# A change to a kernel

A Trainium2 kernel in raw Bass. Each change is traced through the code before it is run; then its result is given, and at the end why.

## The inputs

From the reference program:

~~~python
kernel_name = 'mk_gnn_preln_d2_gnn_r8_20d13c'
~~~

The reference program's inputs, by name, type and shape:

~~~text
x: float32 [1250, 512]
src: int32 [20000]
dst: int32 [20000]
L0_gnn_norm1_g: float32 [512]
L0_gnn_norm1_b: float32 [512]
L0_gnn_norm2_g: float32 [512]
L0_gnn_norm2_b: float32 [512]
L0_gnn_W_conv: float32 [512, 512]
L0_gnn_b_conv: float32 [512]
L0_gnn_Wq: float32 [512, 512]
L0_gnn_Wk: float32 [512, 512]
L0_gnn_Wv: float32 [512, 512]
L0_gnn_Wo: float32 [512, 512]
L0_gnn_proj: float32 [256, 64]
L1_gnn_eps: float32 []
L1_gnn_W1: float32 [512, 1024]
L1_gnn_b1: float32 [1024]
L1_gnn_g1: float32 [1024]
L1_gnn_be1: float32 [1024]
L1_gnn_W2: float32 [1024, 512]
L1_gnn_b2: float32 [512]
L1_gnn_g2: float32 [512]
L1_gnn_be2: float32 [512]
~~~

## The kernel

This version passes the check below. Parts that the changes do not touch are left out, as marked.

~~~python
from contextlib import ExitStack
import concourse.bass as bass
from concourse import mybir
F32 = mybir.dt.float32
F32R = mybir.dt.float32r
F16 = mybir.dt.float16
F8 = mybir.dt.float8e4
I32 = mybir.dt.int32
U8 = mybir.dt.uint8
ALU = mybir.AluOpType
ACT = mybir.ActivationFunctionType
AX = mybir.AxisListType
P = 128
KIB = 1024
N, D, HID, E = 1250, 512, 1024, 20000
HEADS, DH, M, MAXN = 8, 64, 256, 256
LN_EPS = BN_EPS = 1e-5
KEPS = 1e-6
T = 10
L = N // T
FB = D // P
HB = HID // P
CH = 125
NCH = E // CH
G = 8
Q = 4
W = 50
NW = N // W
CODES = T * W
BIG = 16
COLS = [(0, 418), (418, 416), (834, 416)]
NC = len(COLS)
PIECE = 2 * L
WIN_SHIFT, WIN_MUL = 16, 1311
TILE_SHIFT, TILE_MUL = 17, 1049
assert all(d * WIN_MUL >> WIN_SHIFT == d // W and d * TILE_MUL >> TILE_SHIFT == d // L for d in range(N))
assert NCH == 160 and L * T == N and W * NW == N and CODES <= 512 and BIG * CH <= 2048
PARAMS = [("n1g", FB), ("n1b", FB), ("n2g", FB), ("n2b", FB), ("bc", FB),
          ("b1", HB), ("g1", HB), ("be1", HB), ("b2", FB), ("g2", FB), ("be2", FB)]
NPAR = sum(n for _, n in PARAMS)
# ... lines 41 to 43 left out
SLOTS = [s.split() for s in (
# ... lines 45 to 47 left out
STATS_AT = 6
ATT = [name for slot in SLOTS for name in slot]
assert len(SLOTS) >= NW
def conv_order():
    out = [("A", f, 0) for f in range(FB)]
    for c in range(NC):
        if c + 1 < NC:
            out += [("A", f, c + 1) for f in range(FB)]
        out += [("C", f, c) for f in range(FB)]
    return out
CONV = conv_order()
A1_FIRST = [(f, c) for f in (0, 1) for c in range(NC)]
A1_REST = [(f, c) for c in range(NC) for f in (2, 3)]
def plan_banks():
    place, used = {}, [0] * 8
    def take(name, bank):
        place[name] = (bank, used[bank])
        used[bank] += 1
    take("codes", 2)
    take("ranges", 3)
    take("rowranges", 4)
    for n, name in enumerate(ATT):
        take(name, 2 + n % 6)
    for n, (kind, f, c) in enumerate(CONV):
        take(f"{kind}{f}{c}", n % 8)
    for n, (f, c) in enumerate(A1_FIRST):
        take(f"B{f}{c}", n)
    for i in range(T):
        take(f"x{i}", 6)
        take(f"g{i}", 7)
    for n, (f, c) in enumerate(A1_REST):
        take(f"B{f}{c}", n)
    n = 6
    for b in range(HB):
        for c in range(NC):
            take(f"Z{b}{c}", n % 8)
            n += 1
    n = 0
    for f in range(FB):
        for c in range(NC):
            take(f"U{f}{c}", n % 6)
            n += 1
        for j in range(3):
            take(f"out{f}{j}", 6 + (3 * f + j) % 2)
    return place
PLACE = plan_banks()
W1_AT = (4, 8)
OUT_TILES = [(0, 4), (4, 8), (8, 10)]
class Own:
    def __init__(self, eng, sem):
        self.eng, self.sem, self.n = eng, sem, 0
    def mark(self, ins):
        self.n += 1
        ins.then_inc(self.sem, 1)
        return self.n
    def after(self, n):
        self.eng.wait_ge(self.sem, n)
    def step(self, ins):
        self.after(self.mark(ins))
def gnn_kernel(nc, x, src, dst, params, eps, w_conv, wq, wk, wv, wo, proj, w1, w2, out):
    with ExitStack() as ctx:
        sems = {}
        def sem(name):
            if name not in sems:
                sems[name] = ctx.enter_context(nc.semaphore(name))
            return sems[name]
        def place(name, shape, dt, kib):
            pad = nc.sbuf_tensor(name + "_at", [P, int(kib * KIB)], U8)
            pad.__enter__()
            it = nc.sbuf_tensor(name, shape, dt)
            t = it.__enter__()
            it.__exit__(None, None, None)
            pad.__exit__(None, None, None)
            return t
# ... lines 122 to 148 left out
        bn_s = place("bn_s", [P, HB], F32, 87.09375)
        bn_t = place("bn_t", [P, HB], F32, 87.125)
# ... lines 151 to 161 left out
        AT = place("AT", [L, T, N], F16, 8)
# ... lines 163 to 167 left out
        S = place("S", [CH, P, NCH + G], F16, 88)
# ... lines 169 to 192 left out
        agg_lo = place("agg_lo", [P, FB, N], F32R, 107.5625)
        tmpr = place("tmpr", [P, 2, COLS[0][1]], F32, 127.25)
        aggf = place("aggf", [P, 4, COLS[0][1]], F32, 130.75)
        rdb = place("rdb", [P, N], F32, 138)
        indb = place("indb", [P, N], F32, 143)
        wc_hi = place("wc_hi", [P, FB, D], F32R, 182.25)
        wc_lo = place("wc_lo", [P, FB, D], F32R, 190.25)
        x1 = place("x1", [L, T, D], F32, 154)
        w1_hi = place("w1_hi", [P, FB, HID], F32R, 138)
        w1_lo = place("w1_lo", [P, FB, HID], F32R, 174)
        w1_s = place("w1_s", [P, 2, HID], F32, 190)
        hring1 = place("hring1", [L, 3, D], F32, 198.25)
        a_hi = place("a_hi", [P, HB, N], F32R, 8)
        a_lo = place("a_lo", [P, HB, N], F32R, 47.125)
        zr = place("zr", [P, 2, N], F32, 127.25)
        w20_s = place("w20_s", [P, HB, P], F32, 190)
        w20_hi = place("w20_hi", [P, HB, P], F32R, 194)
        w20_lo = place("w20_lo", [P, HB, P], F32R, 198)
        w2_s = place("w2_s", [P, HB, 3 * P], F32, 88)
        w2_hi = place("w2_hi", [P, HB, 3 * P], F32R, 100)
        w2_lo = place("w2_lo", [P, HB, 3 * P], F32R, 112)
        ur = place("ur", [P, 2, N], F32, 138)
        orr = place("orr", [P, 2, N], F32, 174)
        banks = [ctx.enter_context(nc.psum_tensor(f"bank{i}", [P, 512], F32)) for i in range(8)]
        full = [sem(f"full{i}") for i in range(8)]
        free = [sem(f"free{i}") for i in range(8)]
        def open_group(eng, name):
            bank, turn = PLACE[name]
            if turn:
                eng.wait_ge(free[bank], turn)
            return banks[bank]
        def close_group(ins, name):
            ins.then_inc(full[PLACE[name][0]], 1)
        def read_group(eng, name):
            bank, turn = PLACE[name]
            eng.wait_ge(full[bank], turn + 1)
            return banks[bank]
        def free_group(ins, name):
            ins.then_inc(free[PLACE[name][0]], 1)
        def pcol(name, k=0, n=1):
            return par[:, PAR0[name] + k:PAR0[name] + k + n]
        x_t = x.rearrange("(t l) d -> t l d", l=L)
        out_t = out.rearrange("(t l) d -> l t d", l=L)
        dst_t, src_t = (a.rearrange("(c e) -> c e", e=CH) for a in (dst, src))
        def w_t(w):
            return w.rearrange("(k p) n -> p k n", p=P)
        NCONST = 14
        block = ctx.enter_context(nc.Block())
        @block.sync
        def _(sp):
            for a, d in enumerate((dst_t, src_t)):
                sp.dma_start(edge[:, a, 0, :], d[0:P, :]).then_inc(sem("d_edge"), 16)
            sp.wait_ge(sem("s_epad"), 1)
            for a, d in enumerate((dst_t, src_t)):
                sp.dma_start(edge[0:NCH - P, a, 1, :], d[P:NCH, :]).then_inc(sem("d_edge"), 16)
            for i in range(4):
                sp.dma_start(xring[:, i % 4, :], x_t[i]).then_inc(sem(f"d_x{i % 4}"), 16)
            sp.dma_start(wA[:], w_t(wv)).then_inc(sem("d_wA"), 16)
            sp.dma_start(wB[:], w_t(wk)).then_inc(sem("d_wB"), 16)
            for i in range(4, T):
                sp.wait_ge(sem("s_hh"), i - 3)
                sp.dma_start(xring[:, i % 4, :], x_t[i]).then_inc(sem(f"d_x{i % 4}"), 16)
            sp.wait_ge(full[PLACE["V1"][0]], PLACE["V1"][1] + 1)
            sp.dma_start(wA[:], w_t(wq)).then_inc(sem("d_wA"), 16)
            sp.wait_ge(full[PLACE["K1"][0]], PLACE["K1"][1] + 1)
            sp.dma_start(wB[:], w_t(wo)).then_inc(sem("d_wB"), 16)
            sp.wait_ge(full[PLACE["Q1"][0]], PLACE["Q1"][1] + 1)
            sp.dma_start(wA[:], w_t(w_conv)).then_inc(sem("d_wA"), 16)
            sp.wait_ge(full[PLACE["WO1"][0]], PLACE["WO1"][1] + 1)
            sp.wait_ge(sem("s_wc"), 1)
            for half in range(2):
                sp.dma_start(x1[:, 5 * half:5 * half + 5, :],
                             x_t[5 * half:5 * half + 5].rearrange("t l d -> l t d")).then_inc(sem(f"d_x1{half}"), 16)
            sp.wait_ge(full[PLACE["C32"][0]], PLACE["C32"][1] + 1)
            sp.dma_start(w1_s[:], w_t(w1)[:, 0:2, :]).then_inc(sem("d_w1"), 16)
            sp.wait_ge(sem("s_w1"), 1)
            sp.dma_start(w1_s[:], w_t(w1)[:, 2:4, :]).then_inc(sem("d_w1"), 16)
            sp.wait_ge(sem("s_w1"), 2)
            sp.dma_start(w20_s[:], w_t(w2)[:, :, 0:P]).then_inc(sem("d_w20"), 16)
            sp.wait_ge(full[PLACE["Z72"][0]], PLACE["Z72"][1] + 1)
            sp.dma_start(w2_s[:], w_t(w2)[:, :, P:]).then_inc(sem("d_w2"), 16)
            for f in range(FB - 1):
                sp.wait_ge(sem("s_out"), 3 * (f + 1))
                sp.dma_start(out_t[:, :, f * P:(f + 1) * P], x1[:, :, f * P:(f + 1) * P])\
                  .then_inc(sem("d_out"), 16)
            for j, (t0, t1) in enumerate(OUT_TILES):
                sp.wait_ge(sem("s_out"), 3 * (FB - 1) + j + 1)
                sp.dma_start(out_t[:, t0:t1, (FB - 1) * P:], x1[:, t0:t1, (FB - 1) * P:]).then_inc(sem("d_out"), 16)
            sp.wait_ge(sem("d_out"), 16 * (FB - 1 + len(OUT_TILES)))
        @block.gpsimd
        def _(pool):
            own = Own(pool, sem("own_pool"))
            pool.memset(edge[:, :, 1, :], 0).then_inc(sem("s_epad"), 1)
            c = sem("s_const")
            own.step(pool.memset(ident[:], 0.0))
            pool.affine_select(out=ident[:], in_=ident[:], compare_op=ALU.not_equal, fill=1.0, base=0,
                               pattern=[[-1, P]], channel_multiplier=1).then_inc(c, 1)
# ... lines 290 to 316 left out
            def inverse_root(dst_ap, var, tmp, width):
                own.step(pool.tensor_scalar(tmp, var, LN_EPS, None, ALU.add))
                own.step(pool.tensor_tensor(dst_ap, tmp, minus_half[0:var.shape[0], 0:width], ALU.pow))
            def row_scales(i, n, done):
                s, b, tmp = ln_s[:, i:i + n], ln_b[:, i:i + n], ln_tmp[:, 0, i:i + n]
                inverse_root(s, mv_row[:, i:i + n, 1], tmp, n)
                own.step(pool.tensor_tensor(ln_tmp[:, 1, i:i + n], mv_row[:, i:i + n, 0], s, ALU.mult))
                pool.tensor_scalar(b, ln_tmp[:, 1, i:i + n], -1.0, None, ALU.mult).then_inc(done, 1)
            def batch_scales(k, n, g, b, done):
                s, t = bn_s[:, k:k + n], bn_t[:, k:k + n]
                inverse_root(bn_tmp[:, 1, k:k + n], mv_f[:, k:k + n, 1], bn_tmp[:, 0, k:k + n], n)
                own.step(pool.tensor_tensor(s, bn_tmp[:, 1, k:k + n], g, ALU.mult))
                own.step(pool.tensor_tensor(bn_tmp[:, 0, k:k + n], mv_f[:, k:k + n, 0], s, ALU.mult))
                pool.tensor_tensor(t, b, bn_tmp[:, 0, k:k + n], ALU.subtract).then_inc(done, 1)
            def low_rows(i, rows, h_done, base):
                pool.wait_ge(sem(h_done), base + i + 1)
                pool.tensor_tensor(hl[:, i, :], rows[:, i % 3, :], hh[:, i, :], ALU.subtract)\
                    .then_inc(sem("s_hl"), 1)
# ... lines 335 to 360 left out
            pool.wait_ge(sem("s_wch"), 1)
            pool.tensor_tensor(wc_lo[:], wA[:], wc_hi[:].bitcast(F32), ALU.subtract).then_inc(sem("s_wc"), 1)
            n = 0
            for kind, f, ci in CONV:
                if kind == "A":
                    c0, w = COLS[ci]
                    pool.wait_ge(sem("s_agh"), n + 1)
                    pool.tensor_tensor(agg_lo[:, f, c0:c0 + w], aggf[:, n % 4, 0:w],
                                       agg_hi[:, f, c0:c0 + w].bitcast(F32), ALU.subtract)\
                        .then_inc(sem("s_agl"), 1)
                    n += 1
            pool.wait_ge(sem("s_mv2"), 1)
            batch_scales(0, FB, pcol("n2g", 0, FB), pcol("n2b", 0, FB), sem("s_bn2"))
            def add_rows(i):
                pool.wait_ge(sem("s_hb"), i + 1)
                pool.wait_ge(sem("s_hhb"), i + 1)
                pool.tensor_tensor(x1[:, i, :], x1[:, i, :], hring1[:, i % 3, :], ALU.add).then_inc(sem("s_x1h"), 1)
            for i in range(T):
                pool.wait_ge(sem("s_mvb"), i + 1)
# ... lines 380 to 384 left out
            def low_agg1(order):
                nonlocal n
                for f, ci in order:
                    c0, w = COLS[ci]
                    pool.wait_ge(sem("s_agh1"), n + 1)
                    pool.tensor_tensor(agg_lo[:, f, c0:c0 + w], aggf[:, n % 4, 0:w],
                                       agg_hi[:, f, c0:c0 + w].bitcast(F32), ALU.subtract)\
                        .then_inc(sem("s_agl1"), 1)
                    n += 1
            low_agg1(A1_FIRST)
            low_agg1(A1_REST)
            def low_z(b):
                pool.wait_ge(sem("s_ah"), b + 1)
                pool.tensor_tensor(a_lo[:, b, :], zr[:, b % 2, :], a_hi[:, b, :].bitcast(F32), ALU.subtract)\
                    .then_inc(sem("s_al"), 1)
            for b in range(HB):
                pool.wait_ge(sem("s_mvz"), b + 1)
                batch_scales(b, 1, pcol("g1", b), pcol("be1", b), sem("s_bnz"))
                low_z(b)
                if b == 1:
                    pool.wait_ge(sem("s_w2h"), 1)
                    pool.tensor_tensor(w20_lo[:], w20_s[:], w20_hi[:].bitcast(F32), ALU.subtract)\
                        .then_inc(sem("s_w2"), 1)
            pool.wait_ge(sem("s_w2h"), 2)
            pool.tensor_tensor(w2_lo[:], w2_s[:], w2_hi[:].bitcast(F32), ALU.subtract).then_inc(sem("s_w2"), 1)
            for f in range(FB):
                pool.wait_ge(sem("s_mvu"), f + 1)
                batch_scales(f, 1, pcol("g2", f), pcol("be2", f), sem("s_bnu"))
        @block.scalar
        def _(act):
            def copy(o, i, scale=1.0):
                return act.activation(o, i, ACT.Copy, scale=scale)
            def rows_T(i):
                ps = read_group(act, f"hT{i}")
                free_group(copy(hT[:, :, i * L:(i + 1) * L],
                                ps[:, 0:FB * L].rearrange("p (f l) -> p f l", f=FB)), f"hT{i}")
            def rows(i):
                act.wait_ge(sem(f"d_x{i % 4}"), 16 * (i // 4 + 1))
                act.wait_ge(sem("s_rs"), i // 2 + 1)
                if i >= 3:
                    act.wait_ge(sem("s_hl"), i - 2)
                    act.wait_ge(full[PLACE[f"hT{i - 3}"][0]], PLACE[f"hT{i - 3}"][1] + 1)
                act.activation(hring[:, i % 3, :], xring[:, i % 4, :], ACT.Relu,
                               bias=ln_b[:, i:i + 1], scale=ln_s[:, i:i + 1]).then_inc(sem("s_h"), 1)
                act.activation(hh[:, i, :], xring[:, i % 4, :], ACT.Relu,
                               bias=ln_b[:, i:i + 1], scale=ln_s[:, i:i + 1]).then_inc(sem("s_hh"), 1)
            SCALE = float(DH) ** -0.25
            def attention(name):
                if name[:2] == "hT":
                    rows_T(int(name[2]))
                elif name == "PT":
                    ps = read_group(act, name)
                    copy(projT[:], ps[:, 0:M])
                    free_group(copy(par[:], ps[:, M:M + NPAR]), name)
                elif name[0] == "V":
                    nt = int(name[1])
                    act.wait_ge(sem("s_vones"), 1)
                    ps = read_group(act, name)
                    free_group(copy(vaug[:, nt, :, 0:DH], ps[:].rearrange("p (h d) -> p h d", h=HEADS)), name)
                elif name in ("Q0", "Q1", "K0", "K1"):
                    a, f = "QK".index(name[0]), 2 * int(name[1])
                    ps = read_group(act, name)[:].rearrange("p (f n) -> p f n", f=2)
                    copy(tqk[:, a, f:f + 2, :], ps, SCALE).then_inc(sem("s_tqk"), 1)
                    free_group(act.activation(sq[:, a, f:f + 2, :], ps, ACT.Square, scale=SCALE), name)
                elif name in ("UK3", "UK7"):
                    h0 = 0 if name == "UK3" else 4
                    act.wait_ge(sem("s_nbk"), 1 + h0 // 4)
                    if h0:
                        act.wait_ge(full[PLACE["KV1"][0]], PLACE["KV1"][1] + 1)
                    else:
                        act.wait_ge(sem("s_hl"), T)
# ... lines 456 to 460 left out
                elif name[:2] == "UQ":
                    h = int(name[2])
                    act.wait_ge(sem("s_nbq"), h + 1)
                    if h >= 2:
                        act.wait_ge(full[PLACE[f"QT{h - 2}"][0]], PLACE[f"QT{h - 2}"][1] + 1)
                    ps = read_group(act, name)
                    act.activation(qf[:, h % 2, 0, :], ps[:, 0:M], ACT.Exp, bias=nbq[:, h, 0:1])
# ... lines 468 to 473 left out
                elif name[:2] == "QT":
                    h = int(name[2])
                    if h >= 2:
                        o = f"O{(h - 2) // 2}"
                        act.wait_ge(full[PLACE[o][0]], PLACE[o][1] + 1)
                    ps = read_group(act, name)
                    free_group(copy(qfT[:, h % 2], ps[:].rearrange("p (m n) -> p m n", m=2)), name)
# ... lines 481 to 495 left out
            act.wait_ge(sem("d_wA"), 48)
            act.wait_ge(full[PLACE["O3"][0]], PLACE["O3"][1] + 1)
            copy(wc_hi[:], wA[:]).then_inc(sem("s_wch"), 1)
            n = 0
            for kind, f, ci in CONV:
                if kind == "A":
                    c0, w = COLS[ci]
                    act.wait_ge(sem("s_agf"), n + 1)
                    copy(agg_hi[:, f, c0:c0 + w], aggf[:, n % 4, 0:w]).then_inc(sem("s_agh"), 1)
                    n += 1
            act.wait_ge(sem("s_bn2"), 1)
            for j in range(N // PIECE):
                for f in (0, 1):
                    y = hT[:, f, j * PIECE:(j + 1) * PIECE]
                    act.activation(y, y, ACT.Identity, bias=bn_t[:, f:f + 1], scale=bn_s[:, f:f + 1])\
                       .then_inc(sem("s_yna"), 1)
            def rows_T1(i):
                ps = read_group(act, f"g{i}")
                free_group(copy(hT[:, :, i * L:(i + 1) * L],
                                ps[:, 0:FB * L].rearrange("p (f l) -> p f l", f=FB))
                           , f"g{i}")
            for i in range(T):
                act.wait_ge(sem("s_rsb"), i + 1)
                if i >= 3:
                    act.wait_ge(sem("s_x1h"), i - 2)
                    act.wait_ge(sem("s_hlb"), i - 2)
                    act.wait_ge(full[7], PLACE[f"g{i - 3}"][1] + 1)
                act.activation(hring1[:, i % 3, :], x1[:, i, :], ACT.Relu,
                               bias=ln_b[:, i:i + 1], scale=ln_s[:, i:i + 1]).then_inc(sem("s_hb"), 1)
                act.activation(hh[:, i, :], x1[:, i, :], ACT.Relu,
                               bias=ln_b[:, i:i + 1], scale=ln_s[:, i:i + 1]).then_inc(sem("s_hhb"), 1)
                if i:
                    rows_T1(i - 1)
                if i in W1_AT:
                    half = W1_AT.index(i)
                    act.wait_ge(sem("d_w1"), 16 * (half + 1))
                    copy(w1_hi[:, 2 * half:2 * half + 2, :], w1_s[:]).then_inc(sem("s_w1h"), 1)
            rows_T1(T - 1)
            n = 0
            def high_agg1(order):
                nonlocal n
                for f, ci in order:
                    c0, w = COLS[ci]
                    act.wait_ge(sem("s_agf1"), n + 1)
                    copy(agg_hi[:, f, c0:c0 + w], aggf[:, n % 4, 0:w]).then_inc(sem("s_agh1"), 1)
                    n += 1
            high_agg1(A1_FIRST)
            high_agg1(A1_REST)
            def z_out(b, ci):
                c0, w = COLS[ci]
                if ci == 0 and b >= 2:
                    act.wait_ge(sem("s_al"), b - 1)
                ps = read_group(act, f"Z{b}{ci}")
                ins = act.activation(zr[:, b % 2, c0:c0 + w], ps[:, 0:w], ACT.Identity, bias=pcol("b1", b))
                free_group(ins, f"Z{b}{ci}")
            def z_norm(b):
                act.wait_ge(sem("s_bnz"), b + 1)
                act.activation(zr[:, b % 2, :], zr[:, b % 2, :], ACT.Relu,
                               bias=bn_t[:, b:b + 1], scale=bn_s[:, b:b + 1]).then_inc(sem("s_a"), 1)
            for b in range(HB):
                z_out(b, 0)
                if b:
                    z_norm(b - 1)
                z_out(b, 1)
                z_out(b, 2)
                if b == 1:
                    act.wait_ge(sem("d_w20"), 16)
                    copy(w20_hi[:], w20_s[:]).then_inc(sem("s_w2h"), 1)
            z_norm(HB - 1)
            act.wait_ge(sem("d_w2"), 16)
            copy(w2_hi[:], w2_s[:]).then_inc(sem("s_w2h"), 1)
            def u_out(f, ci):
                c0, w = COLS[ci]
                ps = read_group(act, f"U{f}{ci}")
                ins = act.activation(ur[:, f % 2, c0:c0 + w], ps[:, 0:w], ACT.Identity, bias=pcol("b2", f))
                free_group(ins, f"U{f}{ci}")
            def u_norm(f):
                act.wait_ge(sem("s_bnu"), f + 1)
                if f >= 2:
                    act.wait_ge(full[PLACE[f"out{f - 2}2"][0]], PLACE[f"out{f - 2}2"][1] + 1)
                for t0, t1 in OUT_TILES:
                    act.activation(orr[:, f % 2, t0 * L:t1 * L], ur[:, f % 2, t0 * L:t1 * L], ACT.Relu,
                                   bias=bn_t[:, f:f + 1], scale=bn_s[:, f:f + 1]).then_inc(sem("s_o"), 1)
            for f in range(FB):
                u_out(f, 0)
                if f:
                    u_norm(f - 1)
                u_out(f, 1)
                u_out(f, 2)
            u_norm(FB - 1)
        @block.vector
        def _(dve):
            own = Own(dve, sem("own_dve"))
            dve.wait_ge(sem("d_edge"), 64)
            own.mark(dve.tensor_scalar(quo[:, 0], edge[:, 0], float(WIN_MUL), None, ALU.mult))
            own.step(dve.tensor_scalar(quo[:, 1], edge[:, 1], float(TILE_MUL), None, ALU.mult))
            own.mark(dve.tensor_scalar(quo[:, 0], quo[:, 0], WIN_SHIFT, None, ALU.logical_shift_right))
            own.step(dve.tensor_scalar(quo[:, 1], quo[:, 1], TILE_SHIFT, None, ALU.logical_shift_right))
            own.mark(dve.scalar_tensor_tensor(code_r[:, 0], quo[:, 0], float(CODES - W), edge[:, 0], ALU.mult, ALU.add))
            own.mark(dve.scalar_tensor_tensor(code_r[:, 2], quo[:, 1], float(-L), edge[:, 1], ALU.mult, ALU.add))
            own.mark(dve.tensor_reduce(wm[:, 0, :], quo[:, 0], AX.X, ALU.min))
            own.step(dve.tensor_reduce(wm[:, 1, :], quo[:, 0], AX.X, ALU.max))
            dve.scalar_tensor_tensor(code_r[:, 1], quo[:, 1], float(W), code_r[:, 0], ALU.mult, ALU.add)\
               .then_inc(sem("s_prep"), 1)
            dve.wait_ge(sem("s_const"), NCONST)
# ... lines 601 to 604 left out
            ps = read_group(dve, "ranges")
            own.step(dve.tensor_scalar(sel[:, 0, :], ps[0:NW, 0:NCH], win_of_lane[:, 0:1], None, ALU.is_le))
            ins = dve.scalar_tensor_tensor(sel[:, 1, :], ps[0:NW, NCH:2 * NCH], win_of_lane[:, 0:1],
                                           sel[:, 0, :], ALU.is_ge, ALU.mult)
            free_group(ins, "ranges")
            dve.wait_ge(free[PLACE["ranges"][0]], PLACE["ranges"][1] + 1)
            own.step(dve.tensor_tensor(sel[:, 0, :], sel[:, 1, :], chunk_down[:], ALU.mult))
            own.step(dve.tensor_tensor(sel[:, 1, :], sel[:, 1, :], chunk_up[:], ALU.mult))
            dve.tensor_reduce(red[:], sel[:], AX.X, ALU.max).then_inc(sem("s_red"), 1)
            def row_stats(i):
                dve.wait_ge(sem(f"d_x{i % 4}"), 16 * (i // 4 + 1))
                own.step(dve.bn_stats(st_row[:, i % 2, :], xring[:, i % 4, :]))
                ins = dve.bn_aggr(mv_row[:, i, :], st_row[:, i % 2, :])
                if i % 2:
                    ins.then_inc(sem("s_mv"), 1)
# ... lines 620 to 622 left out
            row = ps[0:1, 0:2 * NW].rearrange("p (a t) -> p a t", a=2)
            own.step(dve.tensor_scalar(rng_f[:, 0, :], row[:, 0, :], -1.0, float(NCH), ALU.mult, ALU.add))
            own.step(dve.tensor_scalar(rng_f[:, 1, :], rng_f[:, 0, :], float(NCH - 1), None, ALU.min))
            own.step(dve.scalar_tensor_tensor(rng_f[:, 2, :], rng_f[:, 1, :], 1.0, row[:, 1, :], ALU.add, ALU.max))
            own.mark(dve.tensor_copy(ranges[:, :, 0], rng_f[:, 1, :]))
            own.mark(dve.tensor_copy(ranges[:, :, 1], rng_f[:, 2, :]))
            own.step(dve.tensor_tensor(rng_f[:, 3, :], rng_f[:, 2, :], rng_f[:, 1, :], ALU.subtract))
            ins = dve.tensor_reduce(most[:], rng_f[:, 3, :], AX.X, ALU.max)
            free_group(ins, "rowranges")
            own.step(dve.tensor_reduce(most_f[:], rng_f[:, 3, :], AX.X, ALU.max))
            def attention(name):
# ... lines 634 to 651 left out
                elif name[:2] == "UQ":
# ... lines 653 to 655 left out
                    dve.scalar_tensor_tensor(nbq[:, h, :], diag[:, 0, h, :], -1.0, qmax[:, h, :],
                                             ALU.mult, ALU.subtract).then_inc(sem("s_nbq"), 1)
                elif name[0] == "O":
                    g = int(name[1])
# ... lines 660 to 668 left out
                elif name[0] == "D":
                    c0, w = COLS[int(name[1])]
                    if name == "D0":
                        dve.wait_ge(full[PLACE["UQ7"][0]], PLACE["UQ7"][1] + 1)
                    ps = read_group(dve, name)
                    own.mark(dve.tensor_scalar(indb[:, c0:c0 + w], ps[:, 0:w], 1.0, None, ALU.min))
# ... lines 675 to 691 left out
            def feature_stats(f, ci, ap, stat_block=None):
                return dve.bn_stats(st_f[:, stat_block if stat_block is not None else f, ci, :], ap)
# ... lines 694 to 765 left out
            def finish_agg():
                f, ci, k, mark = pend.pop(0)
                c0, w = COLS[ci]
                own.after(mark)
                if k >= 4:
                    dve.wait_ge(sem("s_agl"), k - 3)
                dve.scalar_tensor_tensor(aggf[:, k % 4, 0:w], indb[:, c0:c0 + w], bn_t[:, f:f + 1],
                                         tmpr[:, k % 2, 0:w], ALU.mult, ALU.add).then_inc(sem("s_agf"), 1)
            for kind, f, ci in CONV:
                c0, w = COLS[ci]
                name = f"{kind}{f}{ci}"
                if kind == "A":
                    ps = read_group(dve, name)
                    if n >= 2:
                        dve.wait_ge(sem("s_agf"), n - 1)
                    mark = own.mark(dve.scalar_tensor_tensor(tmpr[:, n % 2, 0:w], ps[:, 0:w], bn_s[:, f:f + 1],
                                                             rdb[:, c0:c0 + w], ALU.mult, ALU.mult))
                    pend.append((f, ci, n, mark))
                    n += 1
                    finish_agg()
                    dve.sem_inc(free[PLACE[name][0]], 1)
                else:
                    ps = read_group(dve, name)
                    ins = dve.scalar_tensor_tensor(hT[:, f, c0:c0 + w], ps[:, 0:w], neg_bc[:, f:f + 1],
# ... lines 790 to 799 left out
            for j in range(N // PIECE):
                for f in (2, 3):
                    y = hT[:, f, j * PIECE:(j + 1) * PIECE]
                    dve.tensor_scalar(y, y, bn_s[:, f:f + 1], bn_t[:, f:f + 1], ALU.mult, ALU.add)\
                       .then_inc(sem("s_ynd"), 1)
            def low_rows(i):
                dve.wait_ge(sem("s_hb"), i + 1)
                dve.wait_ge(sem("s_hhb"), i + 1)
                dve.tensor_tensor(hl[:, i, :], hring1[:, i % 3, :], hh[:, i, :], ALU.subtract)\
                   .then_inc(sem("s_hlb"), 1)
            dve.wait_ge(sem("d_par"), 64)
            own.mark(dve.tensor_scalar(eps1[:], eps_col[:], 1.0, None, ALU.add))
            for i in range(T):
                if i % 5 == 0:
                    dve.wait_ge(sem(f"d_x1{i // 5}"), 16)
                ps = read_group(dve, f"x{i}")
                ins = dve.tensor_tensor(x1[:, i, :], ps[0:L, :], x1[:, i, :], ALU.add)
                free_group(ins, f"x{i}")
                dve.wait_ge(free[6], PLACE[f"x{i}"][1] + 1)
                own.step(dve.bn_stats(st_row[:, i % 2, :], x1[:, i, :]))
                dve.bn_aggr(mv_row[:, i, :], st_row[:, i % 2, :]).then_inc(sem("s_mvb"), 1)
                if i >= 2:
                    low_rows(i - 2)
                if i in W1_AT:
                    half = W1_AT.index(i)
                    dve.wait_ge(sem("s_w1h"), half + 1)
                    dve.tensor_tensor(w1_lo[:, 2 * half:2 * half + 2, :], w1_s[:],
                                      w1_hi[:, 2 * half:2 * half + 2, :].bitcast(F32), ALU.subtract)\
                       .then_inc(sem("s_w1"), 1)
            low_rows(T - 2)
            low_rows(T - 1)
            own.after(own.n)
            for k, (f, ci) in enumerate(A1_FIRST + A1_REST):
                c0, w = COLS[ci]
                if k == 0:
                    dve.wait_ge(free[7], PLACE["g9"][1] + 1)
                ps = read_group(dve, f"B{f}{ci}")
                if k >= 4:
                    dve.wait_ge(sem("s_agl1"), k - 3)
                ins = dve.scalar_tensor_tensor(aggf[:, k % 4, 0:w], hT[:, f, c0:c0 + w], eps1[:, 0:1],
                                               ps[:, 0:w], ALU.mult, ALU.add).then_inc(sem("s_agf1"), 1)
                dve.wait_ge(sem("s_agf1"), k + 1)
                dve.sem_inc(free[PLACE[f"B{f}{ci}"][0]], 1)
            def z_stats(b, ci):
                c0, w = COLS[ci]
                bank, turn = PLACE[f"Z{b}{ci}"]
                dve.wait_ge(free[bank], turn + 1)
                own.mark(feature_stats(b, ci, zr[:, b % 2, c0:c0 + w]))
            def z_high(b):
                dve.wait_ge(sem("s_a"), b + 1)
                dve.tensor_copy(a_hi[:, b, :], zr[:, b % 2, :]).then_inc(sem("s_ah"), 1)
            for b in range(HB):
                z_stats(b, 0)
                if b:
                    z_high(b - 1)
                z_stats(b, 1)
                z_stats(b, 2)
                own.after(own.n)
                dve.bn_aggr(mv_f[:, b, :], st_f[:, b].rearrange("p c s -> p (c s)")).then_inc(sem("s_mvz"), 1)
            z_high(HB - 1)
            dve.wait_ge(sem("s_x1h"), T)
            def out_add(f):
                for j, (t0, t1) in enumerate(OUT_TILES):
                    ps = read_group(dve, f"out{f}{j}")
                    o = x1[:, t0:t1, f * P:(f + 1) * P]
                    ins = dve.tensor_tensor(o, ps[0:L, 0:(t1 - t0) * P].rearrange("p (t d) -> p t d", d=P), o, ALU.add)
                    own.step(ins)
                    dve.sem_inc(free[PLACE[f"out{f}{j}"][0]], 1)
                    dve.sem_inc(sem("s_out"), 1)
            for f in range(FB):
                for ci in range(NC):
                    c0, w = COLS[ci]
                    bank, turn = PLACE[f"U{f}{ci}"]
                    dve.wait_ge(free[bank], turn + 1)
                    own.mark(feature_stats(f, ci, ur[:, f % 2, c0:c0 + w]))
                    if f and ci == 1:
                        out_add(f - 1)
                own.after(own.n)
                dve.bn_aggr(mv_f[:, f, :], st_f[:, f].rearrange("p c s -> p (c s)")).then_inc(sem("s_mvu"), 1)
            out_add(FB - 1)
        @block.tensor
        def _(pe):
            def mm(o, l, r, start, stop):
                return pe.matmul(o, l, r, start=start, stop=stop, skip_group_check=True)
            pe.wait_ge(sem("s_const"), NCONST)
            pe.wait_ge(sem("s_prep"), 1)
            rest = NCH - P
            ps = open_group(pe, "codes")
            for a, k in enumerate((1, 2)):
                pe.transpose(ps[0:CH, a * NCH:a * NCH + P], code_r[:, k, 0, :], ident[:])
                ins = pe.transpose(ps[0:CH, a * NCH + P:(a + 1) * NCH], code_r[0:rest, k, 1, :],
                                   ident[0:rest, 0:rest])
            close_group(ins, "codes")
            ps = open_group(pe, "ranges")
            for a in range(2):
# ... lines 895 to 903 left out
            def turn_rows(i, rows, h_done, name):
                pe.wait_ge(sem(h_done), i + 1)
                ps = open_group(pe, name)
                for f in range(FB):
                    ins = pe.transpose(ps[:, f * L:(f + 1) * L], rows[:, i % 3, f * P:(f + 1) * P], ident[0:L, 0:L])
                close_group(ins, name)
            hT_ready = [False]
            def released(name):
                bank, turn = PLACE[name]
                pe.wait_ge(free[bank], turn + 1)
# ... lines 914 to 1060 left out
            pe.wait_ge(sem("s_hl"), T)
            def split3(ps, w, wts, acts, ks):
                (w_hi, w_lo), (x_hi, x_lo) = wts, acts
                n = 0
                for k in ks:
                    for a, b in ((w_hi, x_hi), (w_hi, x_lo), (w_lo, x_hi)):
                        ins = mm(ps[:, 0:w], a(k), b(k), n == 0, n == 3 * len(ks) - 1)
                        n += 1
                return ins
            def aggregate(kind, blocks, ci):
                c0, w = COLS[ci]
                groups = []
                for f in blocks:
                    ps, fs = open_group(pe, f"{kind}{f}{ci}"), slice(f * P, (f + 1) * P)
                    groups.append((ps[:, 0:w],
                                   [(h[:, k, fs], AT[:, k, c0:c0 + w]) for k in range(T) for h in (hh, hl)],
                                   [(h[:, k, fs], ATlo[:, k, c0:c0 + w]) for k in range(T) for h in (hh, hl)]))
                for f, ins in zip(blocks, accumulate(groups)):
                    close_group(ins, f"{kind}{f}{ci}")
# ... lines 1080 to 1094 left out
            def agg1_rows(k):
                pe.wait_ge(sem("s_hlb"), k + 1)
                for f, ci in first:
                    c0, w = COLS[ci]
                    name = f"B{f}{ci}"
                    ps = open_group(pe, name) if k == 0 else banks[PLACE[name][0]]
                    fs = slice(f * P, (f + 1) * P)
                    mm(ps[:, 0:w], hh[:, k, fs], AT[:, k, c0:c0 + w], k == 0, False)
                    ins = mm(ps[:, 0:w], hl[:, k, fs], AT[:, k, c0:c0 + w], False, k == T - 1)
                    if k == T - 1:
                        close_group(ins, name)
            def agg1_extra():
                with pe.If_lt(big_r, most_r):
                    for f, ci in first:
                        c0, w = COLS[ci]
                        fs = slice(f * P, (f + 1) * P)
                        for k in range(T - 1):
                            for h in (hh, hl):
                                mm(banks[PLACE[f"B{f}{ci}"][0]][:, 0:w], h[:, k, fs], ATlo[:, k, c0:c0 + w], False, False)
                pe.end_ifs()
            def agg1_extra_last():
                pe.wait_ge(sem("s_hlb"), T)
                with pe.If_lt(big_r, most_r):
                    for f, ci in first:
                        c0, w = COLS[ci]
                        fs = slice(f * P, (f + 1) * P)
                        for h in (hh, hl):
                            mm(banks[PLACE[f"B{f}{ci}"][0]][:, 0:w], h[:, T - 1, fs], ATlo[:, T - 1, c0:c0 + w],
                               False, False)
                pe.end_ifs()
# ... lines 1125 to 1143 left out
            pe.wait_ge(sem("s_w1"), 2)
            for b in range(HB):
                for ci in range(NC):
                    c0, w = COLS[ci]
                    if b == 0:
                        pe.wait_ge(sem("s_agl1"), len(A1_FIRST) + 2 * (ci + 1))
                    ps = open_group(pe, f"Z{b}{ci}")
                    bs = slice(b * P, (b + 1) * P)
                    ins = split3(ps, w, (lambda k: w1_hi[:, k, bs], lambda k: w1_lo[:, k, bs]),
                                 (lambda k: agg_hi[:, k, c0:c0 + w], lambda k: agg_lo[:, k, c0:c0 + w]), range(FB))
                    close_group(ins, f"Z{b}{ci}")
            def out_rows(f):
                for j, (t0, t1) in enumerate(OUT_TILES):
                    pe.wait_ge(sem("s_o"), 3 * f + j + 1)
                    ps = open_group(pe, f"out{f}{j}")
                    for i in range(t0, t1):
                        ins = pe.transpose(ps[0:L, (i - t0) * P:(i - t0 + 1) * P],
                                           orr[:, f % 2, i * L:(i + 1) * L], ident[:])
                    close_group(ins, f"out{f}{j}")
            for f in range(FB):
                pe.wait_ge(sem("s_w2"), 1 if f == 0 else 2)
                if f == 0:
                    for k in range(HB):
                        pe.wait_ge(sem("s_al"), k + 1)
                        for ci in range(NC):
                            c0, w = COLS[ci]
                            ps = open_group(pe, f"U{f}{ci}") if k == 0 else banks[PLACE[f"U{f}{ci}"][0]]
                            for n, (a, b) in enumerate(((w20_hi, a_hi), (w20_hi, a_lo), (w20_lo, a_hi))):
                                ins = mm(ps[:, 0:w], a[:, k, :], b[:, k, c0:c0 + w], k == n == 0, k == HB - 1 and n == 2)
                            if k == HB - 1:
                                close_group(ins, f"U{f}{ci}")
                    continue
                fs = slice((f - 1) * P, f * P)
                for ci in range(NC):
                    c0, w = COLS[ci]
                    ps = open_group(pe, f"U{f}{ci}")
                    ins = split3(ps, w, (lambda k: w2_hi[:, k, fs], lambda k: w2_lo[:, k, fs]),
                                 (lambda k: a_hi[:, k, c0:c0 + w], lambda k: a_lo[:, k, c0:c0 + w]), range(HB))
                    close_group(ins, f"U{f}{ci}")
                    if ci == 1:
                        out_rows(f - 1)
            out_rows(FB - 1)
def kernel(**inputs):
    import numpy as _np
    import concourse.bacc as _bacc
    from concourse import mybir as _mybir
    from concourse.bass_utils import run_bass_kernel_spmd as _run
    def get(name):
        return _np.ascontiguousarray(inputs[name])
    p0, p1 = "L0_gnn_", "L1_gnn_"
    names = [p0 + "norm1_g", p0 + "norm1_b", p0 + "norm2_g", p0 + "norm2_b", p0 + "b_conv",
             p1 + "b1", p1 + "g1", p1 + "be1", p1 + "b2", p1 + "g2", p1 + "be2"]
    arrays = {
# ... lines 1197 to 1199 left out
        "w_conv": get(p0 + "W_conv"), "wq": get(p0 + "Wq"), "wk": get(p0 + "Wk"), "wv": get(p0 + "Wv"),
        "wo": get(p0 + "Wo"), "proj": get(p0 + "proj"), "w1": get(p1 + "W1"), "w2": get(p1 + "W2"),
    }
    nc = _bacc.Bacc("TRN2", target_bir_lowering=False, num_devices=1)
    args = {k: nc.dram_tensor(k, a.shape, _mybir.dt.from_np(a.dtype), kind="ExternalInput").ap()
            for k, a in arrays.items()}
    o = nc.dram_tensor("out", (N, D), _mybir.dt.float32, kind="ExternalOutput").ap()
# ... lines 1207 to 1210 left out
~~~

## The check

Each version is built for the chip and then run in the instruction-level simulator with its race detector on. The run must end, and the outputs must be finite and agree with the reference within bounds. A version can fail by a data race, a semaphore race, a deadlock, NaN or inf, wrong values, a read of memory that it has not written, or a refusal by the build. The simulator fills memory that was never written with NaN and refuses most reads of bytes that still belong to an earlier tile.

## Change 1, to the kernel above

~~~diff
--- before.py
+++ after.py
@@ -91,7 +91,7 @@
             take(f"out{f}{j}", 6 + (3 * f + j) % 2)
     return place
 PLACE = plan_banks()
-W1_AT = (4, 8)
+W1_AT = (3, 7)
 OUT_TILES = [(0, 4), (4, 8), (8, 10)]
 class Own:
     def __init__(self, eng, sem):
@@ -205,12 +205,10 @@
         a_hi = place("a_hi", [P, HB, N], F32R, 8)
         a_lo = place("a_lo", [P, HB, N], F32R, 47.125)
         zr = place("zr", [P, 2, N], F32, 127.25)
-        w20_s = place("w20_s", [P, HB, P], F32, 190)
-        w20_hi = place("w20_hi", [P, HB, P], F32R, 194)
-        w20_lo = place("w20_lo", [P, HB, P], F32R, 198)
-        w2_s = place("w2_s", [P, HB, 3 * P], F32, 88)
-        w2_hi = place("w2_hi", [P, HB, 3 * P], F32R, 100)
-        w2_lo = place("w2_lo", [P, HB, 3 * P], F32R, 112)
+        w2_s, w2_hi, w2_lo = ([place(f"w2_{kind}{f}", [P, HB, P], F32 if kind == "s" else F32R, at)
+                               for f, at in enumerate(ats)]
+                              for kind, ats in (("s", (190, 202, 96, 108)), ("hi", (194, 88, 100, 112)),
+                                                ("lo", (198, 92, 104, 116))))
         ur = place("ur", [P, 2, N], F32, 138)
         orr = place("orr", [P, 2, N], F32, 174)
         banks = [ctx.enter_context(nc.psum_tensor(f"bank{i}", [P, 512], F32)) for i in range(8)]
@@ -268,9 +266,12 @@
             sp.wait_ge(sem("s_w1"), 1)
             sp.dma_start(w1_s[:], w_t(w1)[:, 2:4, :]).then_inc(sem("d_w1"), 16)
             sp.wait_ge(sem("s_w1"), 2)
-            sp.dma_start(w20_s[:], w_t(w2)[:, :, 0:P]).then_inc(sem("d_w20"), 16)
-            sp.wait_ge(full[PLACE["Z72"][0]], PLACE["Z72"][1] + 1)
-            sp.dma_start(w2_s[:], w_t(w2)[:, :, P:]).then_inc(sem("d_w2"), 16)
+            for f in range(FB):
+                if f == 1:
+                    sp.wait_ge(sem("s_x1h"), T)
+                if f == 2:
+                    sp.wait_ge(full[PLACE["Z72"][0]], PLACE["Z72"][1] + 1)
+                sp.dma_start(w2_s[f][:], w_t(w2)[:, :, f * P:(f + 1) * P]).then_inc(sem(f"d_w2{f}"), 16)
             for f in range(FB - 1):
                 sp.wait_ge(sem("s_out"), 3 * (f + 1))
                 sp.dma_start(out_t[:, :, f * P:(f + 1) * P], x1[:, :, f * P:(f + 1) * P])\
@@ -400,13 +401,8 @@
             for b in range(HB):
                 pool.wait_ge(sem("s_mvz"), b + 1)
                 batch_scales(b, 1, pcol("g1", b), pcol("be1", b), sem("s_bnz"))
-                low_z(b)
-                if b == 1:
-                    pool.wait_ge(sem("s_w2h"), 1)
-                    pool.tensor_tensor(w20_lo[:], w20_s[:], w20_hi[:].bitcast(F32), ALU.subtract)\
-                        .then_inc(sem("s_w2"), 1)
-            pool.wait_ge(sem("s_w2h"), 2)
-            pool.tensor_tensor(w2_lo[:], w2_s[:], w2_hi[:].bitcast(F32), ALU.subtract).then_inc(sem("s_w2"), 1)
+                if b < HB - 1:
+                    low_z(b)
             for f in range(FB):
                 pool.wait_ge(sem("s_mvu"), f + 1)
                 batch_scales(f, 1, pcol("g2", f), pcol("be2", f), sem("s_bnu"))
@@ -550,8 +546,15 @@
                 free_group(ins, f"Z{b}{ci}")
             def z_norm(b):
                 act.wait_ge(sem("s_bnz"), b + 1)
-                act.activation(zr[:, b % 2, :], zr[:, b % 2, :], ACT.Relu,
-                               bias=bn_t[:, b:b + 1], scale=bn_s[:, b:b + 1]).then_inc(sem("s_a"), 1)
+                for c0, w in [(0, N)] if b < HB - 1 else COLS:
+                    z = zr[:, b % 2, c0:c0 + w]
+                    act.activation(z, z, ACT.Relu, bias=bn_t[:, b:b + 1], scale=bn_s[:, b:b + 1])\
+                       .then_inc(sem("s_a"), 1)
+            def w2_high(f):
+                act.wait_ge(sem(f"d_w2{f}"), 16)
+                if f == 1:
+                    act.wait_ge(full[PLACE["Z72"][0]], PLACE["Z72"][1] + 1)
+                copy(w2_hi[f][:], w2_s[f][:]).then_inc(sem("s_w2h"), 1)
             for b in range(HB):
                 z_out(b, 0)
                 if b:
@@ -559,11 +562,9 @@
                 z_out(b, 1)
                 z_out(b, 2)
                 if b == 1:
-                    act.wait_ge(sem("d_w20"), 16)
-                    copy(w20_hi[:], w20_s[:]).then_inc(sem("s_w2h"), 1)
+                    w2_high(0)
             z_norm(HB - 1)
-            act.wait_ge(sem("d_w2"), 16)
-            copy(w2_hi[:], w2_s[:]).then_inc(sem("s_w2h"), 1)
+            w2_high(1)
             def u_out(f, ci):
                 c0, w = COLS[ci]
                 ps = read_group(act, f"U{f}{ci}")
@@ -582,6 +583,9 @@
                     u_norm(f - 1)
                 u_out(f, 1)
                 u_out(f, 2)
+                if f == 0:
+                    w2_high(2)
+                    w2_high(3)
             u_norm(FB - 1)
         @block.vector
         def _(dve):
@@ -820,8 +824,8 @@
                 dve.bn_aggr(mv_row[:, i, :], st_row[:, i % 2, :]).then_inc(sem("s_mvb"), 1)
                 if i >= 2:
                     low_rows(i - 2)
-                if i in W1_AT:
-                    half = W1_AT.index(i)
+                if i - 2 in W1_AT:
+                    half = W1_AT.index(i - 2)
                     dve.wait_ge(sem("s_w1h"), half + 1)
                     dve.tensor_tensor(w1_lo[:, 2 * half:2 * half + 2, :], w1_s[:],
                                       w1_hi[:, 2 * half:2 * half + 2, :].bitcast(F32), ALU.subtract)\
@@ -848,15 +852,27 @@
             def z_high(b):
                 dve.wait_ge(sem("s_a"), b + 1)
                 dve.tensor_copy(a_hi[:, b, :], zr[:, b % 2, :]).then_inc(sem("s_ah"), 1)
+            def w2_low(f):
+                dve.wait_ge(sem("s_w2h"), f + 1)
+                dve.tensor_tensor(w2_lo[f][:], w2_s[f][:], w2_hi[f][:].bitcast(F32), ALU.subtract)\
+                   .then_inc(sem("s_w2"), 1)
             for b in range(HB):
                 z_stats(b, 0)
                 if b:
                     z_high(b - 1)
+                if b == 3:
+                    w2_low(0)
                 z_stats(b, 1)
                 z_stats(b, 2)
                 own.after(own.n)
                 dve.bn_aggr(mv_f[:, b, :], st_f[:, b].rearrange("p c s -> p (c s)")).then_inc(sem("s_mvz"), 1)
-            z_high(HB - 1)
+            for ci, (c0, w) in enumerate(COLS):
+                dve.wait_ge(sem("s_a"), HB + ci)
+                z, hi = zr[:, (HB - 1) % 2, c0:c0 + w], a_hi[:, HB - 1, c0:c0 + w]
+                own.step(dve.tensor_copy(hi, z))
+                dve.tensor_tensor(a_lo[:, HB - 1, c0:c0 + w], z, hi.bitcast(F32), ALU.subtract)\
+                   .then_inc(sem("s_al"), 1)
+            w2_low(1)
             dve.wait_ge(sem("s_x1h"), T)
             def out_add(f):
                 for j, (t0, t1) in enumerate(OUT_TILES):
@@ -876,6 +892,9 @@
                         out_add(f - 1)
                 own.after(own.n)
                 dve.bn_aggr(mv_f[:, f, :], st_f[:, f].rearrange("p c s -> p (c s)")).then_inc(sem("s_mvu"), 1)
+                if f == 0:
+                    w2_low(2)
+                    w2_low(3)
             out_add(FB - 1)
         @block.tensor
         def _(pe):
@@ -1161,23 +1180,22 @@
                                            orr[:, f % 2, i * L:(i + 1) * L], ident[:])
                     close_group(ins, f"out{f}{j}")
             for f in range(FB):
-                pe.wait_ge(sem("s_w2"), 1 if f == 0 else 2)
+                pe.wait_ge(sem("s_w2"), f + 1)
                 if f == 0:
                     for k in range(HB):
-                        pe.wait_ge(sem("s_al"), k + 1)
                         for ci in range(NC):
+                            pe.wait_ge(sem("s_al"), k + 1 + (ci if k == HB - 1 else 0))
                             c0, w = COLS[ci]
                             ps = open_group(pe, f"U{f}{ci}") if k == 0 else banks[PLACE[f"U{f}{ci}"][0]]
-                            for n, (a, b) in enumerate(((w20_hi, a_hi), (w20_hi, a_lo), (w20_lo, a_hi))):
+                            for n, (a, b) in enumerate(((w2_hi[0], a_hi), (w2_hi[0], a_lo), (w2_lo[0], a_hi))):
                                 ins = mm(ps[:, 0:w], a[:, k, :], b[:, k, c0:c0 + w], k == n == 0, k == HB - 1 and n == 2)
                             if k == HB - 1:
                                 close_group(ins, f"U{f}{ci}")
                     continue
-                fs = slice((f - 1) * P, f * P)
                 for ci in range(NC):
                     c0, w = COLS[ci]
                     ps = open_group(pe, f"U{f}{ci}")
-                    ins = split3(ps, w, (lambda k: w2_hi[:, k, fs], lambda k: w2_lo[:, k, fs]),
+                    ins = split3(ps, w, (lambda k: w2_hi[f][:, k, :], lambda k: w2_lo[f][:, k, :]),
                                  (lambda k: a_hi[:, k, c0:c0 + w], lambda k: a_lo[:, k, c0:c0 + w]), range(HB))
                     close_group(ins, f"U{f}{ci}")
                     if ci == 1:
~~~

### Trace

1. Hunks in order.
- `W1_AT` goes from (4, 8) to (3, 7).
- The w20/w2 tensors become four 4 KiB triples: s at 190, 202, 96, 108; hi at 194, 88, 100, 112; lo at 198, 92, 104, 116.
- SP issues four loads on `d_w20`..`d_w23`, with `s_x1h` before f=1 and full Z72 before f=2.
- Pool drops both w2_lo subtractions, their `s_w2h` waits, and low_z(7).
- ACT splits z_norm(7) into three pieces and adds `w2_high`.
- DVE makes w1_lo one trip later, gains `w2_low`, and does the a_hi/a_lo split for block 7.
- PE waits `s_w2` at f+1, waits `s_al` per column piece for k=7, and indexes the new lists.

2. W1 schedule. ACT copies w1_hi half 0 at i=3 and half 1 at i=7. DVE tests `i - 2 in W1_AT`, so it acts at i=5 and i=9. ACT i=7 needs `d_w1` 32, which needs `s_w1` 1 from DVE i=5, which needs `s_w1h` 1 from ACT i=3. DVE i=5 first runs low_rows(3), which needs ACT row 3, and that is issued before the ACT copy. DVE i=9 waits for `s_w1h` 2 from ACT i=7; ACT row 7 needs `s_hlb` 5, given by low_rows(4) at DVE i=6. There is no cycle. w1_hi at 138..154 covers rdb and indb. ACT i=3 follows `s_rsb` 4, which descends from DVE's fourth `s_mvb`, issued after DVE's last use of those buffers.

3. Map of the new tensors. hring1 is [L, 3, 512] F32 at 198.25: slot 0 is 198.25..200.25, slot 1 is 200.25..202.25, slot 2 is 202.25..204.25. w1_s is 190..198. Thus w2_s[0] and w2_hi[0] lie in w1_s, w2_lo[0] (198..202) in slots 0 and 1, and w2_s[1] (202..206) in the end of slot 1 and all of slot 2. What else lives at 204.25..206 is not printed. The rest lies at 88..120, over agg_lo from 107.5625 on; agg_hi's place is not printed.

4. w2_s[0]: the load follows `s_w1` 2, which is raised by DVE's last read of w1_s; ACT's read precedes that through `s_w1h` 2. Ordered.

5. w2_s[1]: who still reads slots 1 and 2 when SP issues it? SP has waited `s_w1` 2 and `sem("s_x1h"), T`, nothing more. Slot 1 last held row 7, slot 2 row 8.
 Row 7: pool's add_rows(7) precedes `s_x1h` 10. DVE low_rows(7) runs at i=9 just before the w1_lo instruction, on the same queue. PE's g7 transposes are followed by ACT rows_T1(7) at i=8, ahead of row 9. Ordered.
 Row 8 has three readers: pool add_rows(8), DVE low_rows(8), and the PE transposes of g8.

6. Does `s_x1h` = 10 imply low_rows(8)? The tenth increment is add_rows(9), which waits `s_hb` 10 and `s_hhb` 10. ACT row 9 waits `s_rsb` 10, `s_x1h` 7, `s_hlb` 7 and full g6. `s_hlb` 7 is low_rows(6). `s_rsb` 10 comes from the `s_mvb` 10 chain, whose DVE bn_aggr(9) is issued before low_rows(7). The printed `low_rows(T - 2)` is issued after the loop, hence after the increment that gives `s_w1` 2. So neither SP wait covers it: low_rows(8) reads `hring1[:, 2, :]` with no path to SP's DMA, which writes bytes 202..206. Five Pool lines in that loop are not printed, but the printed add_rows contains no `s_hlb` wait. Pool is one place an unseen edge could enter this chain.

7. Does it imply the g8 transposes? ACT's rows_T1(8) runs at i=9 after both row 9 activations, and ACT's row 9 asks only for g6. PE's transposes of row 8 wait `s_hb` 9; SP waits on neither `full[7]` nor an ACT mark after it. A second reader is unordered. In time the DMA's latency may let both readers finish first, but issue order across engines orders nothing, and the Trainium skill's overview says that engines synchronize only through semaphores.

8. w2_lo[0] over slots 0 and 1: DVE writes it at b=3. DVE's own low_rows precede it and its own later `s_agf1` waits cover them, `free[7]` for g9 covers the PE transposes, and Pool's additions precede its agg_lo work, seen through `s_agl1`. Closed.

9. w2_hi[1] at 88..92: ACT waits full Z72 before writing, so PE has finished reading agg. w2_lo[1] follows through `s_w2h` 2. The f=2 and f=3 loads follow Z72 on SP, and their hi and lo parts chain through `d_w22` and `d_w23`. bn_t ends at 87.15625, below 88.

10. Counting. Pool raises `s_al` seven times (b=0..6). DVE raises it three times, to 8, 9 and 10. The first DVE increment follows `s_a` 8, hence `s_bnz` 8, hence batch_scales(7), issued on Pool after low_z(6). PE at k=7 waits 8, 9, 10. `s_a` reaches 7 by block 6, then 8, 9, 10, matching `HB + ci`. ACT's `s_al` wait at b=7 is 6, still Pool's. Does mixing two producers spoil a wait? Pool's instruction ahead in a FIFO, followed by own waits, keeps the values in sequence.

11. Progress. w2_low(0) at DVE b=3 needs ACT's copy at b=1. w2_low(1) needs the copy after z_norm(7). w2_high(2) and (3) follow u_out(0,2), whose U0 groups need only `s_w2` 1. PE f=1 needs `s_w2` 2, f=2 needs 3, f=3 needs 4, each produced without PE's later work. The a_lo subtraction reads a_hi after `own.step`, so that read-after-write is guarded. Operands are SBUF on DVE and ACT, which is legal.

12. Forecast. The counts, the deadlock candidates and the later weight buffers close. The fault left is the load of `w2_s[1]` over hring1 slot 2: `s_x1h` covers Pool's readers but neither DVE's low_rows(8) nor PE's g8 transposes. Values would probably survive by timing, so a reported data race is the expected first failure. The remaining doubt is the unprinted Pool lines and how the detector treats accesses well separated in time.

Verdict before the run: it fails with a data race (chance of passing: 17 in 100).

### Result

The version failed with a data race.

~~~text
RaceCondition: Single-core race (core 0)
WRITE(w2_s1) without proper synchronization with prior op READ(hring1) which is DVE instruction #473, but this WRITE is only synchronized with DVE instructions through #472. The current op is SDMA packets on HWDGE queue of SP (qSPDynamicHW) engines 0,1,2,3,4,5,6,7,8,9,10,11,12,13,14,15 (#24 on engine 0).
Prior Instruction I-4322 : DVE TensorTensor wait:S[s_hhb]>=9 out=[dt.float16@hl_set+4096:[[5120, 125], [1, 512]]] in=[dt.float32@hring1_set+1024:[[1536, 125], [1, 512]], dt.float16@hh_set+4096:[[5120, 125], [1, 512]]] op=AluOpType.subtract  update:S[s_hlb]++1
Current Instruction I-92 :  SP DMACopy wait:S[s_x1h]>=10 out=[dt.float32@w2_s1_set:[[1024, 128], [128, 8], [1, 128]]] in=[dt.float32@w2_set+128:[[512, 128], [65536, 8], [1, 128]]] queue=qSPDynamicHW mode=Copy oob_is_err=True cce_op=AluOpType.bypass single_packet=False ant_dge_precooked=True  update:S[d_w21]+=16
~~~

## Trying a fix

Steps 5 to 7 found this: the SP write of `w2_s1`, waiting `s_x1h` 10, misses DVE #473, which is `low_rows(8)`; cover stops at #472. The load needs `s_hlb` 9 and, for the second reader in step 7, the full count of `g8`.

~~~diff
--- before.py
+++ after.py
@@ -270,4 +270,6 @@
                 if f == 1:
                     sp.wait_ge(sem("s_x1h"), T)
+                    sp.wait_ge(sem("s_hlb"), T - 1)
+                    sp.wait_ge(full[PLACE["g8"][0]], PLACE["g8"][1] + 1)
                 if f == 2:
                     sp.wait_ge(full[PLACE["Z72"][0]], PLACE["Z72"][1] + 1)
~~~

`s_hlb` 9 closes `low_rows(8)`, and the full count of `g8` closes its PE transposes; row 9 lies in slot 0, outside `w2_s[1]`. Both producers need nothing that SP issues later, so no cycle appears, and each semaphore's later increments come in order from one engine. The space total is unchanged. What remains is a hidden second race, likeliest in the unprinted tenants of 204.25 to 206 or around the two producers of `s_al`. Chance of passing: 81 in 100.

The patched version passed the check.

The patched version passed: the `s_hlb` wait orders the reported pair, the `full` wait orders the `g8` transposes, and the check found no second race; it was not run on a chip. The patch cures the fault by real ordering. It gives up only the overlap of the `w2_s[1]` load with row 8's last DVE and PE readers. The `full` wait for g8 was not tested alone. The forecast's mention of tenants of 204.25 to 206 rested on left-out lines.

## Why change 1 failed

The rule, from the Trainium skill's architecture overview, is that engines synchronize only through semaphores and that unsynced concurrent access to the same memory is a real hazard. The message reports one such pair. Before the change, `w20_s` (190 to 194) missed the ring, and `w2_s` lay at 88 and waited for Z72. The change puts `w2_s[1]` over slot 2 with no wait for `low_rows(8)`, so a chip could load W2 over row 8 of h before DVE reads it. This was not run on a chip.

The trace in hindsight. The forecast was right. Step 6 decided it: the printed chain to `s_x1h` 10 reaches only `s_hlb` 7. The message settles the doubt that the unprinted Pool lines might supply an order.

Step 7 names a second reader; its PE call of `turn_rows` is left out, and no run tested it alone. The patched version waits for g8, so it orders that reader too. Step 10 closes the two-producer `s_al` count. The first run stopped before testing it; the patched version keeps it and passed. An increment that a wait did not count is safe when it is ordered after the ones counted, and DVE's follow Pool's low_z(6) through `s_bnz` 8. Step 12's "Values would probably survive by timing" is a guess, not run.

To carry over. When a DMA load is moved over a ring buffer, list every engine that reads or writes each overlapped slot and follow the awaited semaphores back to the last access of each one. A count raised by one reader covers another only where the chain of waits behind it reaches that other reader's last read.
